# A change to a kernel

A Trainium2 kernel in Tile. Each change is traced through the code before it is run; then its result is given, and at the end why.

## The inputs

The reference program's inputs, by name, type and shape:

~~~text
x: float32 [16, 1024, 256]
adj: int32 [1024, 1024]
L0_gnn_W: float32 [256, 256]
L0_gnn_a: float32 [128]
L1_gnn_W: float32 [256, 256]
L1_gnn_a: float32 [512, 1]
L2_gnn_W: float32 [256, 256]
L2_gnn_a: float32 [4, 128]
L3_gnn_W: float32 [256, 256]
L3_gnn_a: float32 [512, 1]
~~~

## The kernel

This version passes the check below.

~~~python
import math
from contextlib import ExitStack
import concourse.bass as bass
import concourse.tile as tile
from concourse import mybir
from concourse._compat import with_exitstack
from concourse.masks import make_identity
F32 = mybir.dt.float32
BF16 = mybir.dt.bfloat16
I32 = mybir.dt.int32
U8 = mybir.dt.uint8
AF = mybir.ActivationFunctionType
ALU = mybir.AluOpType
AX = mybir.AxisListType
PSUM = bass.MemoryType.PSUM
P = 128
EPS = 1e-5
SHIFT = 60.0
EXP_SHIFT = math.exp(SHIFT)
STREAMS = 4
WBUFS = 19
PREPARATION = (0, 0, 1, 2, 3, 3, 4, 4, 5, 5, 5, 5, 6, 6, 7, 7, 8, 9)
LAYERS = [
    (4, 0.2, 0, 0),
    (1, 0.2, 0, 0),
    (4, 0.2, 128, 1),
    (1, 0.01, 0, 1),
]
@with_exitstack
def kernel_body(ctx: ExitStack, tc: tile.TileContext, x, adj, ws, avs, out):
    nc = tc.nc
    B, N, F = x.shape
    C = N // P
    K = F // P
    HALF = C // 2
    const = ctx.enter_context(tc.tile_pool(name="const", bufs=1))
    ident = const.tile([P, P], F32, name="ident")
    make_identity(nc, ident)
    neghalf = const.tile([P, C], F32, name="neghalf")
    nc.gpsimd.memset(neghalf, -0.5)
    half1 = const.tile([P, 1], F32, name="half1")
    nc.gpsimd.memset(half1, 0.5)
    ones = const.tile([P, P], F32, name="ones")
    nc.gpsimd.memset(ones, 1.0)
    masks = [const.tile([P, C, N], U8, name=f"mask{i}") for i in range(2)]
    wx = []
    for l, (H, _, _, _) in enumerate(LAYERS):
        wx.append(const.tile([P, K, F + 2 * H], F32, name=f"wx{l}"))
    nbias = [const.tile([P, 1], F32, name=f"nbias{l}") for l in range(len(LAYERS))]
    rbias = [const.tile([P, 1], F32, name=f"rbias{l}") for l in range(len(LAYERS))]
    with tc.tile_pool(name="wprep", bufs=2) as wp, tc.tile_pool(
        name="wpsum", bufs=2, space=PSUM
    ) as wps:
        for l, (H, slope, hs, _) in enumerate(LAYERS):
            D = F // H
            nc.sync.dma_start(out=wx[l][:, :, 0:F], in_=ws[l].rearrange("(k p) f -> p k f", p=P))
            a_bc = wp.tile([P, 2, H, D], F32, name="a_bc")
            for part in range(2):
                nc.scalar.dma_start(
                    out=a_bc[:, part],
                    in_=bass.AP(tensor=avs[l].tensor, offset=avs[l].offset + part * D,
                                ap=[[0, P], [hs, H], [1, D]]),
                )
            for k in range(K):
                for part in range(2):
                    prod = wp.tile([P, H, D], F32, name="prod")
                    nc.vector.tensor_mul(
                        prod, wx[l][:, k, 0:F].rearrange("p (h d) -> p h d", h=H), a_bc[:, part])
                    nc.vector.tensor_reduce(
                        wx[l][:, k, F + part * H:F + (part + 1) * H], prod, AX.X, ALU.add)
            sq = wp.tile([P, K, H], F32, name="sq")
            wd = wx[l][:, :, F + H:F + 2 * H]
            nc.vector.tensor_tensor(sq, wd, wd, op=ALU.mult)
            pn = wps.tile([P, H], F32, name="pn")
            for k in range(K):
                nc.tensor.matmul(pn, lhsT=ones, rhs=sq[:, k, :], start=(k == 0),
                                 stop=(k == K - 1))
            bound = wp.tile([P, 1], F32, name="bound")
            nc.vector.tensor_reduce(bound, pn, AX.X, ALU.max)
            nc.gpsimd.tensor_tensor(bound, bound, half1, op=ALU.pow)
            nc.vector.tensor_scalar(nbias[l], bound, -16.01 * slope, None, op0=ALU.mult)
            nc.vector.tensor_scalar(rbias[l], bound, -16.01 * (1.0 - slope), SHIFT,
                                    op0=ALU.mult, op1=ALU.add)
    with tc.tile_pool(name="mprep", bufs=2) as mp, tc.tile_pool(
        name="mpsum", bufs=2, space=PSUM
    ) as mps:
        identb = mp.tile([P, P], BF16, name="identb", bufs=1)
        nc.vector.tensor_copy(identb, ident)
        for ic in range(C):
            a_raw = mp.tile([P, N], I32, name="a_raw")
            nc.sync.dma_start(out=a_raw, in_=adj[ic * P:(ic + 1) * P, :])
            sgn = mp.tile([P, N], BF16, name="sgn")
            nc.vector.tensor_scalar(sgn, a_raw, -1.0, 1.0, op0=ALU.max, op1=ALU.min)
            pm = mps.tile([P, C, P], BF16, name="pm")
            for jc in range(C):
                nc.tensor.transpose(pm[:, jc, :], sgn[:, jc * P:(jc + 1) * P], identb)
            for m, op in ((0, ALU.is_gt), (1, ALU.not_equal)):
                nc.vector.tensor_scalar(masks[m][:, :, ic * P:(ic + 1) * P], pm, 0.0, None, op0=op)
    xpool = ctx.enter_context(tc.tile_pool(name="xpool", bufs=STREAMS))
    prep = ctx.enter_context(tc.tile_pool(name="prep", bufs=2))
    small = ctx.enter_context(tc.tile_pool(name="small", bufs=4))
    work = ctx.enter_context(tc.tile_pool(name="work", bufs=2))
    ps_g = ctx.enter_context(tc.tile_pool(name="ps_g", bufs=2, space=PSUM))
    ps_acc = ctx.enter_context(tc.tile_pool(name="ps_acc", bufs=2, space=PSUM))
    dram = ctx.enter_context(tc.tile_pool(name="dram", bufs=4, space=bass.MemoryType.DRAM))
    ps_p = ctx.enter_context(tc.tile_pool(name="ps_p", bufs=2, space=PSUM))
    L = len(LAYERS)
    steps = order_of_steps(B, L)
    xs = {}
    state = [dict() for _ in steps]
    def load(b):
        xs[b] = xpool.tile([P, C, F], F32, name="x")
        nc.sync.dma_start(out=xs[b], in_=x[b].rearrange("(c p) f -> p c f", p=P))
    def preparation(n):
        b, l = steps[n]
        H, slope, _, _ = LAYERS[l]
        D = F // H
        st = state[n]
        def stats(half):
            if half == 0:
                st["mv"] = small.tile([P, C, 2], F32, name="mv")
                st["bn"] = small.tile([P, C, 6], F32, name="bn")
            for c in range(half * HALF, (half + 1) * HALF):
                nc.vector.bn_stats(st["bn"][:, c, :], xs[b][:, c, :])
                nc.vector.bn_aggr(st["mv"][:, c, :], st["bn"][:, c, :])
            if half == 1:
                rstd = st["rstd"] = small.tile([P, C], F32, name="rstd")
                nc.gpsimd.tensor_scalar(rstd, st["mv"][:, :, 1], EPS, None, op0=ALU.add)
                nc.gpsimd.tensor_tensor(rstd, rstd, neghalf, op=ALU.pow)
                shift = st["shift"] = small.tile([P, C], F32, name="shift")
                nc.gpsimd.tensor_tensor(shift, st["mv"][:, :, 0], rstd, op=ALU.mult)
                nc.gpsimd.tensor_scalar(shift, shift, -1.0, None, op0=ALU.mult)
        def normalise(half):
            xn = st["xn", half] = prep.tile([P, HALF, F], F32, name="t4", bufs=3)
            for q in range(HALF):
                c = half * HALF + q
                nc.scalar.activation(xn[:, q, :], xs[b][:, c, :], AF.Identity,
                                     bias=st["shift"][:, c:c + 1], scale=st["rstd"][:, c:c + 1])
        def transpose(half, k):
            if k == 0:
                st["hT", half] = prep.tile([P, K, HALF * P], F32, name="hT")
            pt = ps_p.tile([P, HALF, P], F32, name="pp")
            for q in range(HALF):
                nc.tensor.transpose(pt[:, q, :], st["xn", half][:, q, k * P:(k + 1) * P], ident)
            nc.scalar.activation(st["hT", half][:, k, :], pt.rearrange("p q i -> p (q i)"),
                                 AF.Relu)
        def project(c):
            if c == 0:
                st["whx"] = prep.tile([P, C, H, D + 1], F32, name="whx", bufs=3)
                st["sd"] = small.tile([P, C, 2 * H], F32, name="sd")
            whx = st["whx"]
            half, q = divmod(c, HALF)
            pw = ps_p.tile([P, F + 2 * H], F32, name="pp")
            for k in range(K):
                nc.tensor.matmul(pw, lhsT=st["hT", half][:, k, q * P:(q + 1) * P],
                                 rhs=wx[l][:, k, :], start=(k == 0), stop=(k == K - 1))
            nc.scalar.activation(whx[:, c, :, D], pw[:, F + H:F + 2 * H], AF.Exp, bias=nbias[l],
                                 scale=slope)
            nc.scalar.activation(st["sd"][:, c, :], pw[:, F:F + 2 * H], AF.Copy)
            if H == 1:
                nc.scalar.activation(whx[:, c, 0, 0:D], pw[:, 0:D], AF.Copy,
                                     scale=whx[:, c, 0, D:D + 1])
            else:
                nc.scalar.activation(whx[:, c, :, 0:D],
                                     pw[:, 0:F].rearrange("p (h d) -> p h d", h=H), AF.Copy)
                nc.gpsimd.tensor_tensor(whx[:, c, :, 0:D], whx[:, c, :, 0:D],
                                        whx[:, c, :, D:D + 1].to_broadcast([P, H, D]),
                                        op=ALU.mult)
        def factors():
            sd = st["sd"]
            rcol = st["rcol"] = small.tile([P, C, H], F32, name="rcol")
            nc.scalar.activation(rcol, sd[:, :, H:2 * H], AF.Exp, bias=rbias[l],
                                 scale=1.0 - slope)
            gcol = st["gcol"] = small.tile([P, C, H], F32, name="gcol")
            nc.scalar.activation(gcol, sd[:, :, 0:H], AF.Exp, bias=rbias[l],
                                 scale=-(1.0 - slope))
            nc.gpsimd.tensor_scalar(gcol, gcol, EXP_SHIFT, None, op0=ALU.min)
        def rows():
            pt = ps_p.tile([C * H, P], F32, name="pp")
            nc.tensor.transpose(pt, st["gcol"].rearrange("p c h -> p (c h)"), ident)
            gT = small.tile([C * H, P], F32, name="gT", bufs=2)
            nc.scalar.activation(gT, pt, AF.Copy)
            st["grow"] = dram.tile([H, C, P], F32, name="grow")
            nc.sync.dma_start(out=st["grow"].rearrange("h c i -> c h i"), in_=gT)
        out = [lambda: stats(0), lambda: stats(1), lambda: normalise(0), lambda: normalise(1)]
        for half in range(2):
            out += [lambda half=half, k=k: transpose(half, k) for k in range(K)]
            out += [lambda c=c: project(c) for c in range(half * HALF, (half + 1) * HALF)]
        return list(zip(PREPARATION, out + [factors, rows], strict=True))
    def fetch(n, h):
        gs = state[n]["gs", h] = work.tile([P, N], F32, name="gs", bufs=2)
        nc.sync.dma_start(out=gs, in_=state[n]["grow"][h].rearrange("c i -> (c i)")
                          .partition_broadcast(P))
    def broadcast(n, h):
        g = state[n]["g", h] = ps_g.tile([P, N], F32, name="g")
        nc.scalar.activation(g, state[n]["gs", h], AF.Copy)
    def weights(n, h, jc):
        w = state[n]["w", h, jc] = work.tile([P, N], F32, name="w", bufs=WBUFS)
        nc.vector.scalar_tensor_tensor(w, state[n]["g", h], state[n]["rcol"][:, jc, h:h + 1],
                                       masks[LAYERS[steps[n][1]][3]][:, jc, :],
                                       op0=ALU.max, op1=ALU.mult)
    def aggregate(n, h, i0, per):
        H = LAYERS[steps[n][1]][0]
        D = F // H
        st = state[n]
        if h == 0 and i0 == 0:
            st["y"] = work.tile([P, C, H, D + 1], F32, name="y")
        acc = ps_acc.tile([P, per, D + 1], F32, name="acc")
        cols = P // 2 if H > 1 else P
        for q in range(per):
            for jc in range(C):
                for o in range((i0 + q) * P, (i0 + q + 1) * P, cols):
                    nc.tensor.matmul(acc[o % P:o % P + cols, q, :],
                                     lhsT=st["w", h, jc][:, o:o + cols],
                                     rhs=st["whx"][:, jc, h, :], start=(jc == 0),
                                     stop=(jc == C - 1))
        nc.scalar.activation(st["y"][:, i0:i0 + per, h, :], acc, AF.Copy)
    def finish(n):
        b, l = steps[n]
        H = LAYERS[l][0]
        D = F // H
        st = state[n]
        def views(half):
            s = slice(half * HALF, (half + 1) * HALF)
            return (xs[b][:, s, :].rearrange("p c (h d) -> p (c h) d", h=H),
                    st["y"][:, s, :, 0:D].rearrange("p c h d -> p (c h) d"),
                    st["r"][:, s, :].rearrange("p c h -> p (c h)"))
        def divide():
            st["r"] = small.tile([P, C, H], F32, name="r")
            nc.vector.reciprocal(st["r"], st["y"][:, :, :, D])
        def scaled(half):
            xh, yh, r = views(half)
            nc.gpsimd.tensor_tensor(yh, yh, r[:, :, None].to_broadcast([P, HALF * H, D]),
                                    op=ALU.mult)
            if l < L - 1:
                e = st["e", half] = prep.tile([P, HALF * H, D], F32, name="t4", bufs=3)
                nc.gpsimd.tensor_scalar(e, yh, 0.0, -3.0e38, op0=ALU.min, op1=ALU.max)
        def exponential(half):
            if l < L - 1:
                nc.scalar.activation(st["e", half], st["e", half], AF.Exp)
        def add(half):
            xh, yh, r = views(half)
            if l < L - 1:
                e = st["e", half]
                nc.vector.scalar_tensor_tensor(e, e, -1.0, yh, op0=ALU.add, op1=ALU.max)
                nc.gpsimd.tensor_add(xh, xh, e)
                return
            nc.vector.scalar_tensor_tensor(xh, yh, 0.0, xh, op0=ALU.max, op1=ALU.add)
            nc.sync.dma_start(
                out=out[b, half * HALF * P:(half + 1) * HALF * P, :].rearrange(
                    "(c p) f -> p c f", p=P), in_=xs[b][:, half * HALF:(half + 1) * HALF, :])
            if half == 1 and b + STREAMS < B:
                load(b + STREAMS)
        return [(0, divide), (0, lambda: scaled(0)), (1, lambda: scaled(1)),
                (1, lambda: exponential(0)), (2, lambda: exponential(1)),
                (2, lambda: add(0)), (3, lambda: add(1))]
    def groups(n):
        if LAYERS[steps[n][1]][0] == 1:
            return [(0, i, 1) for i in range(C)]
        return [(h, i, HALF) for h in range(LAYERS[steps[n][1]][0]) for i in (0, HALF)]
    tiles = [(n, h, jc) for n, (b, l) in enumerate(steps) for h in range(LAYERS[l][0])
             for jc in range(C)]
    place = {t: i for i, t in enumerate(tiles)}
    done = {"tiles": 0, "g": 0, "gs": 0, "free": 0, "prepared": 0, "wanted": 0}
    agenda = []
    def prepare(upto):
        while agenda and (agenda[0][0] <= upto or agenda[0][1] < done["wanted"]):
            _, n, piece, last = agenda.pop(0)
            piece()
            if last:
                done["prepared"] = n + 1
                fetch_heads()
    def plan(n, at):
        new = preparation(n)
        agenda.extend((at + k, n, piece, i == len(new) - 1) for i, (k, piece) in enumerate(new))
        agenda.sort(key=lambda a: a[:2])
    def fetch_heads():
        while done["gs"] < min(done["g"] + 2 * C, len(tiles)):
            n, h, _ = tiles[done["gs"]]
            if n >= done["prepared"]:
                break
            fetch(n, h)
            done["gs"] += C
    def emit_tiles(upto, must=False):
        while done["tiles"] < min(upto, len(tiles)):
            i = done["tiles"]
            while done["g"] <= min(i + C // 2, len(tiles) - 1):
                n, h, _ = tiles[done["g"]]
                if n >= done["prepared"]:
                    if i < done["g"] or not must:
                        break
                    done["wanted"] = n + 1
                    prepare(-1)
                broadcast(n, h)
                done["g"] += C
                fetch_heads()
            if i >= done["g"]:
                return
            weights(*tiles[i])
            done["tiles"] += 1
    for b in range(STREAMS):
        load(b)
    ready_at = [-1] * len(steps)
    last = {}
    for n, (b, l) in enumerate(steps):
        ready_at[n] = last.get(b % STREAMS, -9)
        last[b % STREAMS] = n
    for n in range(2):
        plan(n, -99)
        prepare(0)
    ending = []
    with tc.manual_schedule():
        for n in range(len(steps)):
            for k, (h, i0, per) in enumerate(groups(n)):
                if n + 2 < len(steps) and k == (0 if ready_at[n + 2] < n - 1 else 4):
                    plan(n + 2, 8 * n + k)
                emit_tiles(place[n, h, C - 1] + 1, must=True)
                aggregate(n, h, i0, per)
                if i0 + per == C:
                    done["free"] = place[n, h, C - 1] + 1
                while ending and ending[0][0] <= k:
                    ending.pop(0)[1]()
                prepare(8 * n + k)
                ahead = 4 if per > 1 else 2
                emit_tiles(min(done["tiles"] + ahead, done["free"] + WBUFS))
            for _, piece in ending:
                piece()
            ending = finish(n)
        for _, piece in ending:
            piece()
def order_of_steps(B, L):
    depth = B // STREAMS * L
    one = [[(k // L * STREAMS + s, k % L) for k in range(depth)] for s in range(STREAMS)]
    at = [0] * STREAMS
    turns = [0, 1, 2, 0, 3, 2] + [0, 1, 2, 3] * depth
    steps = []
    for s in turns:
        if at[s] < depth:
            steps.append(one[s][at[s]])
            at[s] += 1
    return steps
_OUT = ((16, 1024, 256), "float32")
def kernel(**inputs):
    import numpy as np
    import concourse.bacc as bacc
    from concourse.bass_utils import run_bass_kernel_spmd
    nc = bacc.Bacc("TRN2", target_bir_lowering=False, num_devices=1)
    arrays, aps = {}, {}
    for name, a in inputs.items():
        a = np.ascontiguousarray(a)
        arrays[f"in_{name}"] = a
        aps[name] = nc.dram_tensor(f"in_{name}", a.shape, mybir.dt.from_np(a.dtype),
                                   kind="ExternalInput").ap()
    out = nc.dram_tensor("out_0", _OUT[0], mybir.dt.from_np(np.dtype(_OUT[1])),
                         kind="ExternalOutput").ap()
    with tile.TileContext(nc) as tc:
        kernel_body(tc, aps["x"], aps["adj"], [aps[f"L{l}_gnn_W"] for l in range(4)],
                         [aps[f"L{l}_gnn_a"] for l in range(4)], out)
    r = run_bass_kernel_spmd(nc, [arrays], core_ids=[0])
    return r.results[0]["out_0"]
~~~

## The check

Each version is built for the chip and then run in the instruction-level simulator with its race detector on. The run must end, and the outputs must be finite and agree with the reference within bounds. A version can fail by a data race, a semaphore race, a deadlock, NaN or inf, wrong values, a read of memory that it has not written, or a refusal by the build. The simulator fills memory that was never written with NaN and refuses most reads of bytes that still belong to an earlier tile. Tile gives a tile its slot at its first write; tiles of one tag take their slots in the order in which the code first writes them, while other ready work may be reordered; a deadlock over slots is found when the kernel is built.

## Change 1, to the kernel above

~~~diff
--- before.py
+++ after.py
@@ -18,8 +18,11 @@
 SHIFT = 60.0
 EXP_SHIFT = math.exp(SHIFT)
 STREAMS = 4
-WBUFS = 19
-PREPARATION = (0, 0, 1, 2, 3, 3, 4, 4, 5, 5, 5, 5, 6, 6, 7, 7, 8, 9)
+WBUFS = 17
+PREPARATION = {
+    1: (0, (0, 0, 2, 3, 4, 4, 5, 5, 6, 6, 6, 6, 7, 7, 8, 8, 9, 10, 10, 12)),
+    4: (-4, (0, 0, 2, 3, 4, 4, 7, 7, 7, 7, 7, 7, 9, 9, 9, 9, 10, 11, 11, 13)),
+}
 LAYERS = [
     (4, 0.2, 0, 0),
     (1, 0.2, 0, 0),
@@ -96,7 +99,7 @@
                 nc.tensor.transpose(pm[:, jc, :], sgn[:, jc * P:(jc + 1) * P], identb)
             for m, op in ((0, ALU.is_gt), (1, ALU.not_equal)):
                 nc.vector.tensor_scalar(masks[m][:, :, ic * P:(ic + 1) * P], pm, 0.0, None, op0=op)
-    xpool = ctx.enter_context(tc.tile_pool(name="xpool", bufs=STREAMS))
+    xpool = ctx.enter_context(tc.tile_pool(name="xpool", bufs=STREAMS + 1))
     prep = ctx.enter_context(tc.tile_pool(name="prep", bufs=2))
     small = ctx.enter_context(tc.tile_pool(name="small", bufs=4))
     work = ctx.enter_context(tc.tile_pool(name="work", bufs=2))
@@ -109,7 +112,6 @@
     xs = {}
     state = [dict() for _ in steps]
     def load(b):
-        xs[b] = xpool.tile([P, C, F], F32, name="x")
         nc.sync.dma_start(out=xs[b], in_=x[b].rearrange("(c p) f -> p c f", p=P))
     def preparation(n):
         b, l = steps[n]
@@ -131,7 +133,7 @@
                 nc.gpsimd.tensor_tensor(shift, st["mv"][:, :, 0], rstd, op=ALU.mult)
                 nc.gpsimd.tensor_scalar(shift, shift, -1.0, None, op0=ALU.mult)
         def normalise(half):
-            xn = st["xn", half] = prep.tile([P, HALF, F], F32, name="t4", bufs=3)
+            xn = st["xn", half] = prep.tile([P, HALF, F], F32, name="xn")
             for q in range(HALF):
                 c = half * HALF + q
                 nc.scalar.activation(xn[:, q, :], xs[b][:, c, :], AF.Identity,
@@ -186,19 +188,31 @@
         for half in range(2):
             out += [lambda half=half, k=k: transpose(half, k) for k in range(K)]
             out += [lambda c=c: project(c) for c in range(half * HALF, (half + 1) * HALF)]
-        return list(zip(PREPARATION, out + [factors, rows], strict=True))
+        begin, at = PREPARATION[H]
+        begin = max(begin + 8 * (n - 2), ready[n]) if n > 1 else -99
+        return [(begin + k, piece) for k, piece in
+                zip(at, out + [factors, rows, lambda: fetch_heads(n + 1), lambda: None],
+                    strict=True)]
     def fetch(n, h):
-        gs = state[n]["gs", h] = work.tile([P, N], F32, name="gs", bufs=2)
+        gs = state[n]["gs", h] = work.tile([P, N], F32, name="gs", bufs=1)
         nc.sync.dma_start(out=gs, in_=state[n]["grow"][h].rearrange("c i -> (c i)")
                           .partition_broadcast(P))
     def broadcast(n, h):
         g = state[n]["g", h] = ps_g.tile([P, N], F32, name="g")
         nc.scalar.activation(g, state[n]["gs", h], AF.Copy)
-    def weights(n, h, jc):
-        w = state[n]["w", h, jc] = work.tile([P, N], F32, name="w", bufs=WBUFS)
-        nc.vector.scalar_tensor_tensor(w, state[n]["g", h], state[n]["rcol"][:, jc, h:h + 1],
-                                       masks[LAYERS[steps[n][1]][3]][:, jc, :],
-                                       op0=ALU.max, op1=ALU.mult)
+    def weights(n, h, t):
+        H, _, _, mask = LAYERS[steps[n][1]]
+        st = state[n]
+        w = work.tile([P, N], F32, name="w", bufs=WBUFS)
+        if H > 1:
+            parts = [(t, 0, N)]
+        else:
+            parts = [(t % HALF * 2 + i, t // HALF * (N // 2), N // 2) for i in range(2)]
+        for i, (jc, o, size) in enumerate(parts):
+            st["w", h, jc, o] = w[:, i * size:(i + 1) * size]
+            nc.vector.scalar_tensor_tensor(
+                st["w", h, jc, o], st["g", h][:, o:o + size], st["rcol"][:, jc, h:h + 1],
+                masks[mask][:, jc, o:o + size], op0=ALU.max, op1=ALU.mult)
     def aggregate(n, h, i0, per):
         H = LAYERS[steps[n][1]][0]
         D = F // H
@@ -207,11 +221,12 @@
             st["y"] = work.tile([P, C, H, D + 1], F32, name="y")
         acc = ps_acc.tile([P, per, D + 1], F32, name="acc")
         cols = P // 2 if H > 1 else P
+        origin = 0 if H > 1 else i0 // HALF * (N // 2)
         for q in range(per):
             for jc in range(C):
                 for o in range((i0 + q) * P, (i0 + q + 1) * P, cols):
                     nc.tensor.matmul(acc[o % P:o % P + cols, q, :],
-                                     lhsT=st["w", h, jc][:, o:o + cols],
+                                     lhsT=st["w", h, jc, origin][:, o - origin:o - origin + cols],
                                      rhs=st["whx"][:, jc, h, :], start=(jc == 0),
                                      stop=(jc == C - 1))
         nc.scalar.activation(st["y"][:, i0:i0 + per, h, :], acc, AF.Copy)
@@ -233,7 +248,7 @@
             nc.gpsimd.tensor_tensor(yh, yh, r[:, :, None].to_broadcast([P, HALF * H, D]),
                                     op=ALU.mult)
             if l < L - 1:
-                e = st["e", half] = prep.tile([P, HALF * H, D], F32, name="t4", bufs=3)
+                e = st["e", half] = prep.tile([P, HALF * H, D], F32, name="e")
                 nc.gpsimd.tensor_scalar(e, yh, 0.0, -3.0e38, op0=ALU.min, op1=ALU.max)
         def exponential(half):
             if l < L - 1:
@@ -246,38 +261,42 @@
                 nc.gpsimd.tensor_add(xh, xh, e)
                 return
             nc.vector.scalar_tensor_tensor(xh, yh, 0.0, xh, op0=ALU.max, op1=ALU.add)
+        def store(half):
             nc.sync.dma_start(
                 out=out[b, half * HALF * P:(half + 1) * HALF * P, :].rearrange(
                     "(c p) f -> p c f", p=P), in_=xs[b][:, half * HALF:(half + 1) * HALF, :])
-            if half == 1 and b + STREAMS < B:
-                load(b + STREAMS)
+            after = by_last.index(b) + STREAMS + 1
+            if half == 1 and after < B:
+                allocate(after)
+                load(by_last[after])
         return [(0, divide), (0, lambda: scaled(0)), (1, lambda: scaled(1)),
                 (1, lambda: exponential(0)), (2, lambda: exponential(1)),
-                (2, lambda: add(0)), (3, lambda: add(1))]
+                (2, lambda: add(0)), (3, lambda: add(1))] + (
+                    [(4, lambda: store(0)), (5, lambda: store(1))] if l == L - 1 else [])
     def groups(n):
         if LAYERS[steps[n][1]][0] == 1:
             return [(0, i, 1) for i in range(C)]
         return [(h, i, HALF) for h in range(LAYERS[steps[n][1]][0]) for i in (0, HALF)]
-    tiles = [(n, h, jc) for n, (b, l) in enumerate(steps) for h in range(LAYERS[l][0])
-             for jc in range(C)]
+    tiles = [(n, h, t) for n, (b, l) in enumerate(steps) for h in range(LAYERS[l][0])
+             for t in range(C)]
     place = {t: i for i, t in enumerate(tiles)}
-    done = {"tiles": 0, "g": 0, "gs": 0, "free": 0, "prepared": 0, "wanted": 0}
+    done = {"tiles": 0, "g": 0, "gs": 0, "rows": 0, "free": 0, "prepared": 0}
     agenda = []
     def prepare(upto):
-        while agenda and (agenda[0][0] <= upto or agenda[0][1] < done["wanted"]):
+        while agenda and agenda[0][0] <= upto:
             _, n, piece, last = agenda.pop(0)
             piece()
             if last:
                 done["prepared"] = n + 1
-                fetch_heads()
-    def plan(n, at):
+    def plan(n):
         new = preparation(n)
-        agenda.extend((at + k, n, piece, i == len(new) - 1) for i, (k, piece) in enumerate(new))
+        agenda.extend((at, n, piece, i == len(new) - 1) for i, (at, piece) in enumerate(new))
         agenda.sort(key=lambda a: a[:2])
-    def fetch_heads():
-        while done["gs"] < min(done["g"] + 2 * C, len(tiles)):
+    def fetch_heads(below=0):
+        done["rows"] = max(done["rows"], below)
+        while done["gs"] < min(done["g"] + C, len(tiles)):
             n, h, _ = tiles[done["gs"]]
-            if n >= done["prepared"]:
+            if n >= done["rows"]:
                 break
             fetch(n, h)
             done["gs"] += C
@@ -289,8 +308,7 @@
                 if n >= done["prepared"]:
                     if i < done["g"] or not must:
                         break
-                    done["wanted"] = n + 1
-                    prepare(-1)
+                    prepare(max(a[0] for a in agenda if a[1] == n))
                 broadcast(n, h)
                 done["g"] += C
                 fetch_heads()
@@ -298,26 +316,39 @@
                 return
             weights(*tiles[i])
             done["tiles"] += 1
+    first, last, ready = {}, {}, [0] * len(steps)
+    for n, (b, l) in enumerate(steps):
+        first.setdefault(b, n)
+        ready[n] = 8 * (last[b] + 1) + 4 if b in last else -99
+        last[b] = n
+    by_last = sorted(range(B), key=last.get)
+    def allocate(i):
+        xs[by_last[i]] = xpool.tile([P, C, F], F32, name="x")
+    for i in range(STREAMS + 1):
+        allocate(i)
     for b in range(STREAMS):
         load(b)
-    ready_at = [-1] * len(steps)
-    last = {}
-    for n, (b, l) in enumerate(steps):
-        ready_at[n] = last.get(b % STREAMS, -9)
-        last[b % STREAMS] = n
-    for n in range(2):
-        plan(n, -99)
-        prepare(0)
+    planned = 0
+    def plan_up_to(now):
+        nonlocal planned
+        while planned < len(steps) and (
+                planned < 2 or max(ready[planned], 8 * (planned - 2) - 4) <= now):
+            plan(planned)
+            planned += 1
     ending = []
     with tc.manual_schedule():
+        plan_up_to(-99)
+        prepare(0)
         for n in range(len(steps)):
+            if n == 1:
+                load(by_last[STREAMS])
             for k, (h, i0, per) in enumerate(groups(n)):
-                if n + 2 < len(steps) and k == (0 if ready_at[n + 2] < n - 1 else 4):
-                    plan(n + 2, 8 * n + k)
-                emit_tiles(place[n, h, C - 1] + 1, must=True)
+                plan_up_to(8 * n + k)
+                half = LAYERS[steps[n][1]][0] == 1
+                emit_tiles(place[n, h, HALF - 1 if half and i0 < HALF else C - 1] + 1, must=True)
                 aggregate(n, h, i0, per)
-                if i0 + per == C:
-                    done["free"] = place[n, h, C - 1] + 1
+                if i0 + per == C or (half and i0 + per == HALF):
+                    done["free"] = place[n, h, C - 1 if i0 + per == C else HALF - 1] + 1
                 while ending and ending[0][0] <= k:
                     ending.pop(0)[1]()
                 prepare(8 * n + k)
~~~

### Trace

1. Hunks in order.
 - `WBUFS` goes from 19 to 17. `PREPARATION` becomes a table per H: a begin offset and 20 positions.
 - `xpool` goes from 4 to 5 slots. `load` no longer creates the tile; `allocate` does.
 - `normalise` moves from tag `t4` (3 slots) to its own tag `xn`, with the pool's default of 2.
 - `preparation` returns absolute positions and gains two pieces, `fetch_heads(n + 1)` and an empty marker.
 - `gs` goes from 2 slots to 1.
 - For H = 1, `weights` packs two half rows into one `w` tile; `aggregate` indexes by `origin`.
 - `e` gets its own tag, 2 slots.
 - Stores become pieces at 4 and 5; the next load follows last-use order.
 - `prepare`, `plan`, `fetch_heads` and the forced path change; `plan_up_to` replaces the fixed planning points; `free` moves per half head when H = 1.

2. Space per partition. `xpool` adds 8192 bytes. `prep` replaces 3 x 4096 by 4 x 4096, so adds 4096. `gs` loses 4096 and `w` loses 8192. The net is 0.
 Rough total: const 26080, xpool 5 x 8192 = 40960, prep 16384 + 8192 + 24960 = 49536, small 4864, work 4096 + 69632 + 16640 = 90368. The sum is 211808, against about 212,800. It fits, and it equals the old total. PSUM is unchanged: `g` 4 banks, `acc` 2, `pp` 2.

3. Table lengths. The pieces are 4, then 2 x (2 + 4) = 12, then 4 more: 20. The H = 1 tuple has 20 entries and so does the H = 4 tuple. `strict=True` is met.

4. Half-row tiles. For H = 1, tile t holds jc = `t % HALF * 2 + i` at offset `t // HALF * 512`. Tiles 0..3 give jc 0..7 at 0; tiles 4..7 give them at 512. For i0 = 5, `origin` is 512 and o is 640, so the slice is 128:256 of a 512-wide part, under key (h, jc, 512). The must bound is `HALF - 1` for i0 < 4 and `C - 1` after. Every key is written before it is read. For H = 4 the key offset is 0 on both sides.

5. `w` slots. `emit_tiles(min(done["tiles"] + ahead, done["free"] + WBUFS))` writes tile i only once tile i - 17 lies below `free`, that is, after its last matmul is in the code. The must path goes at most 8 beyond `free`. No cycle.

6. `gs` with one slot. A fetch needs `done["gs"] < done["g"] + C`, so the head before has already been broadcast. `rows` is raised before `prepared`, so a broadcast never meets a missing `gs` key. Closed by `fetch_heads(n + 1)` standing ahead of the marker piece.

7. `xs` order. Steps begin (0,0), (1,0), (2,0), (0,1), (3,0), (2,1), (0,2), (1,1), ... Last uses are batch 0 at 10, 2 at 12, 1 at 15, 3 at 17. Tiles are created 0, 2, 1, 3, 4 but written 0, 1, 2, 3, 4. Batch 6 is loaded at 11*8+5 = 93, after batch 0's stores; its first statistics come at 108. Batch 5 is loaded at 109, first used at 132. Could it demand batch 1's slot by rotation? The earlier kernel loaded batch 6 into a slot after batch 2 finished, while batch 1 was still live, so any freed slot serves. No fault.

8. Reads after the residual add. `ready[n] = 8 * (last[b] + 1) + 4`, while `add(1)` is emitted at 8 * (last + 1) + 3. Statistics therefore follow the add. Before the last step, a forced `prepare` reaches at most 8n + 1 (step 6: 36 + 13 = 49), below the next ready value of 52.

9. `xn` with two slots; the question is whether two preparations overlap too closely. Steady state: H = 1 step n begins at 8n - 16, and H = 4 step n + 1 begins at 8n - 12, four later. The later `normalise(0)` comes at +6 and `normalise(1)` at +7, after the earlier step's transposes at +4 and +6. This fits.

10. First steps, same question.
 - Step 3 is (0,1), H = 1: `max(0 + 8, ready[3])` with ready = 8*(0+1)+4 = 12. It begins at 12.
 - Step 4 is (3,0), H = 4: `max(-4 + 16, -99)` = 12. It begins at 12 too.
 - `plan_up_to(12)`, at n = 1, k = 4, plans both: max(12, 4) <= 12 and max(-99, 12) <= 12.
 
 `agenda.sort(key=lambda a: a[:2])` interleaves them. At 14: normalise(0) of step 3, then of step 4. At 15: normalise(1) of step 3, then of step 4. At 16: transposes of half 0 for step 3, then for step 4. The first writes of `xn` are xn(3,0), xn(4,0), xn(3,1), xn(4,1), with two slots, and all transposes that free the first two are written later. No forced call changes this: step 2 begins at -4 and is prepared at 9.

11. Does the late read really close a cycle, since the transposes run on another engine? Let each engine keep its written order, as `tc.manual_schedule()` indicates.
 - ScalarE at 15 reaches xn(3,1), which waits for the TensorE transposes of xn(3,0) at 16. TensorE can get there: the aggregate at 16 uses tiles 64..71, which the lookahead at 13 and 14 allows (free = 56, limit 73). Those two transposes take both `pp` slots.
 - ScalarE then reaches xn(4,1), which needs xn(4,0) released, so it needs the transposes of step 4, half 0.
 - The first of those writes a third `pp` tile, which needs the Relu of step 3's first `pt`.
 - That Relu is on ScalarE at 16, behind the normalise(1) of step 4 at 15.
 So normalise(1) of step 4 waits for a transpose, the transpose waits for a Relu, and the Relu stands behind that normalise. The Trainium skill's TensorE and PSUM pages support the queue side: ScalarE is strict FIFO, and matmuls stay in program order.

12. Correction to the certainty of step 11: if the builder moved ready Relu work ahead of the blocked normalise, the cycle would open. The body of `manual_schedule` is not printed. In the earlier kernel step 3 was planned at 12 and step 4 at 16, and `t4` had three slots, so it never needed such a move.

13. Other tags. `hT`: hT(3,1) at 18 follows step 3's projects 0..3; hT(4,1) at 19 follows step 4's. `whx`: whx(4) at 19 needs whx(1), last read at 15. `e` is released at 2 and 3. `g` is broadcast at i >= 8m - 4, after head m - 2's weights. `grow` and `small` have 4 and stay within it. None adds a fault.

14. Weighing. Space, indices, half-row keys, `gs` and the `xs` rotation all close. The one fault is `xn` with two slots while steps 3 and 4 both begin at 12: a slot cycle between ScalarE and TensorE, met early and found when the kernel is built. The forecast is a deadlock, with the doubt of step 12 remaining.

Verdict before the run: it deadlocks (chance of passing: 20 in 100).

### Result

The version deadlocked.

~~~text
DeadlockException: Deadlock detected!
Tile pp_441 (needed by I-442, InstMatmult from kernel.py::146) is waiting for a slot of tag 'pp' (without tag= or offset=, a tile's tag is its name) of pool 'ps_p' (bufs=2); all of that tag's slots are held by pp_428, pp_434.
Tile xn_422 (needed by I-423, InstActivation from kernel.py::139) is waiting for a slot of tag 'xn' (without tag= or offset=, a tile's tag is its name) of pool 'prep' (bufs=2); all of that tag's slots are held by xn_412, xn_417.
If the tiles on a line above must be live at the same time, raise bufs= for their tag or give some of them another tag.
  line 387, in kernel: with tile.TileContext(nc) as tc:
~~~

## Trying a fix

The message shows step 11's cycle, but in preparations 0 and 1. `xn_422` wants a slot held by `xn_412` and `xn_417`; `pp_441` wants one held by `pp_428` and `pp_434`. The numbers are too close for aggregates to lie between, so this is likely the start. There `if n > 1 else -99` gives both steps one begin and `plan_up_to(-99)` plans both before `prepare(0)`, so four normalises precede any transpose. Likely `xn_422` is step 1's second half, waiting for its first, `xn_412`; the transpose into `pp_441` waits for a Relu queued behind `xn_422`. The old loop prepared each step alone. Steps 3 and 4 repeat the slip at 12. A repair must separate begins; a third `xn` slot needs 4096 bytes, and about 1,000 remain.

~~~diff
--- before.py
+++ after.py
@@ -190,5 +190,7 @@
             out += [lambda c=c: project(c) for c in range(half * HALF, (half + 1) * HALF)]
         begin, at = PREPARATION[H]
-        begin = max(begin + 8 * (n - 2), ready[n]) if n > 1 else -99
+        begin = st["begin"] = (
+            max(begin + 8 * (n - 2), ready[n], state[n - 1]["begin"] + 4)
+            if n > 1 else 20 * n - 99)
         return [(begin + k, piece) for k, piece in
                 zip(at, out + [factors, rows, lambda: fetch_heads(n + 1), lambda: None],
~~~

Step 1 now begins at -79, after step 0's last piece at -86, and still ends below 0. Step 4 moves from 12 to 16, so its normalise at 18 follows step 3's transposes at 18 in sort order; its marker at 29 precedes its use at 32. Other neighbours already begin at least 4 apart. Space is unchanged. The remaining risk is a later fault that the early deadlock hid, in half-row tiles or the fifth `x` slot. Chance of passing: 85 in 100.

The patched version passed the check.

The run confirms that the patched begins close the deadlock for the check, with no second fault behind it; the version was not run on a chip. "A repair must separate begins" is too strong: preparing step 0 before step 1 is planned, both at -99, also orders the pieces. The patch cures the fault. It gives up the interleaving of preparations 0 and 1 and starts step 4's four positions later; neither half was run alone.

## Why change 1 failed

The rule comes from the code and the message: a slot is freed only after its tile's last use, and inside `tc.manual_schedule()` the written order was not rearranged to let that reader run. The transposes that free an `xn` slot may be written after the normalise that takes it, as for `xn_417`, which the message shows holding a slot. But no Relu that those transposes need for a `pp` tile may stand behind that normalise on ScalarE. Before the change, the loop of `plan(n, -99)` and `prepare(0)` protected the opening, besides three `t4` slots, and it stood outside `tc.manual_schedule()`.

On a chip. The build stops while the instructions are being ordered, so no program exists and nothing reaches a chip.

The trace in hindsight. The forecast was right, but at the wrong pair. Steps 10 and 11 derive the cycle of `xn`, `pp` and a Relu queued behind normalise(1) for steps 3 and 4; the message is about steps 0 and 1. One H = 4 step writes 8 x 64 = 512 aggregate matmuls, so ids near 441 come before step 0 ends.

Step 14 is false: "The one fault is `xn` with two slots while steps 3 and 4 both begin at 12". Steps 0 and 1 both begin at -99 and meet it first. Step 10 began its check at step 3.

Two details are also wrong, and neither changes the forecast. In step 11 the lookahead, held to `ahead` = 4, writes tiles 64 to 67 at 14 and 68 to 71 at 15, not at 13 and 14; their `g` is broadcast at 13, so TensorE still gets there. In step 13 `small` does not have 4 slots for every tag: `gT` has 2.

The result settles step 12's doubt for the opening: the Relu was not moved ahead. The patched version starts steps 3 and 4 at 12 and 16; whether that pair alone deadlocks was not run.

To carry over. When a change turns one-at-a-time preparations into a sorted agenda and cuts a shared tag's slots, write out the piece order for every pair whose pieces overlap in position, starting with the first pair before the main loop. For each write that must wait for a slot, check that nothing needed to free the slot is queued behind that write.
